# A change to a kernel

A Trainium2 kernel in raw Bass. Each change is traced through the code before it is run; then its result is given, and at the end why.

## The inputs

From the reference program:

~~~python
kernel_name = 'mk_recurrent_d1_jaxref_r8_2b962f'
~~~

The reference program's inputs, by name, type and shape:

~~~text
L0_attn_x: float32 [16, 256, 128]
L0_attn_wq: float32 [32, 4, 4]
L0_attn_wk: float32 [32, 4, 4]
L0_attn_wv: float32 [32, 4, 4]
L0_attn_wi: float32 [4, 384]
L0_attn_bi: float32 [4]
L0_attn_wf: float32 [4, 384]
L0_attn_bf: float32 [4]
L0_attn_ln_w: float32 [128]
L0_ffn_router_w: float32 [128, 8]
L0_ffn_router_b: float32 [8]
L0_ffn_w1: float32 [8, 128, 1024]
L0_ffn_b1: float32 [8, 1024]
L0_ffn_w2: float32 [8, 512, 128]
L0_ffn_b2: float32 [8, 128]
~~~

## The kernel

This version passes the check below. Parts that the changes do not touch are left out, as marked.

~~~python
import itertools
from contextlib import ExitStack
import concourse.bass as bass
from concourse import mybir
F32 = mybir.dt.float32
F32R = mybir.dt.float32r
BF16 = mybir.dt.bfloat16
I32 = mybir.dt.int32
ALU = mybir.AluOpType
ACT = mybir.ActivationFunctionType
AX = mybir.AxisListType
P = 128
def mlstm_moe_block(nc, x, wq, wk, wv, wi, bi, wf, bf, ln_w, router_w, router_b, w1, b1, w2, b2, out):
    B, S, D = x.shape
    NTOK = B * S
    T = NTOK // P
    NH = bi.shape[0]
    DH = D // NH
    DA = DH + 1
    E = w1.shape[0]
    H2 = w1.shape[2]
    HID = H2 // 2
    HC = HID // P
    R = B * NH
    NBLK = T + E - 1
    NX = 4
    CH = 3
    DW = D + 1
    assert NBLK % CH == 0 and S == 2 * P and D == P and R == 64
    NCH = NBLK // CH
    XG = 8
    TG = T // XG
    NV = (T + 2) // 3
    DVE_VL = (3, 5, 7, 8, 10)
    GS = 8
    FORGET = 3
    PICK_BANK = (2, 3, 3, 4)
    PICK_COL = (0, 0, S, 0)
    NBS = B // 4
    RIGHTS = {0: ((1, 0), (1, 1)), 1: ((1, 2), (1, 3))}
    RIGHTS.update({b: ((2 + (b - 2) // 4, (b - 2) % 4),) for b in range(2, 4 * (NBS - 1) - 2)})
    NEG = -1.0e30
    GROUPS = [(0, 4), (4, 4), (8, 4), (12, 4)]
    NPC = 8
    TP = T // NPC
    NSTEPS = 25
    GAMMA_AT = (9, 18, 27, 34)
    SCAT_AT = [t * 14 // T for t in range(T)]
    GT = 8
    EPS_LN = 1e-5
    EPS_N = 1e-8
    NL = E + 2 * NH
    VL = D + NL
    BIG = 3.0e38
    xs_dram = nc.dram_tensor("xs_sorted", (NBLK * P, DW), F32).ap()
    y_dram = nc.dram_tensor("y_tokens", (NTOK, D), F32).ap()
    nrow_dram = nc.dram_tensor("negated_rows", (E, H2), F32).ap()
# ... lines 58 to 61 left out
    with ctx:
        def sb(name, shape, dt=F32):
            return ctx.enter_context(nc.sbuf_tensor(name, shape, dt))
        def sem(name):
            return ctx.enter_context(nc.semaphore(name))
# ... lines 67 to 74 left out
        xsT = sb("xsT", [P, 2, D])
        w2_sb = sb("w2_sb", [P, E * HC * D])
        xs_sb = sb("xs_sb", [P, NX, CH, DW])
        ident = sb("ident", [P, P])
# ... lines 79 to 81 left out
        zeros = sb("zeros", [P, S])
# ... lines 83 to 96 left out
        NR = 64
# ... lines 98 to 106 left out
        rmax = sb("rmax", [P, T])
        oh = sb("oh", [P, E, T], BF16)
        ohc = sb("ohc", [P, E * T + 1], BF16)
        rank = sb("rank", [P, E * T + E + 1])
        pos3 = sb("pos3", [P, E, T])
        ecount_i = sb("ecount_i", [P, E], I32)
        epad_i = sb("epad_i", [P, E], I32)
        epad = sb("epad", [P, E])
        eend = sb("eend", [P, E])
        edelta = sb("edelta", [P, E])
        posf = sb("posf", [P, T])
        pos = sb("pos", [P, T], I32)
# ... lines 119 to 126 left out
        left = sb("left", [P, 4, S], BF16)
        sel = sb("sel", [P, NBS, S], BF16)
        lmask = sb("lmask", [P, 2, 4])
# ... lines 130 to 137 left out
        q_all = x_sb[:, :, :].rearrange("p t d -> p (t d)")
# ... lines 139 to 162 left out
        head_bank = ctx.enter_context(nc.psum_tensor("head_bank", [P, NH, 512], F32))
        bank = [ctx.enter_context(nc.psum_tensor(f"bank{i}", [P, 512], F32)) for i in (0, 1, 6, 7)]
        bank[2:2] = [head_bank[:, h, :] for h in range(NH)]
        xT_bank = [bank[i] for i in (0, 1, 6, 7)]
        NQA = 6
        s_x = [sem(f"s_x{i}") for i in range(XG)]
        s_small = sem("s_small")
        s_const = sem("s_const")
# ... lines 171 to 198 left out
        s_dm = sem("s_dm")
        s_sc = sem("s_sc")
        s_cm = sem("s_cm")
        s_o = sem("s_o")
        s_oe = sem("s_oe")
        s_xs = [sem(f"s_xs{i}") for i in range(NX)]
        s_xsp = sem("s_xsp")
        s_xse = sem("s_xse")
# ... lines 207 to 247 left out
        s_pick = sem("s_pick")
        s_picked = sem("s_picked")
        s_seld = sem("s_seld")
        s_qed = sem("s_qed")
        s_lf1 = sem("s_lf1")
        s_sel = sem("s_sel")
        s_rank = sem("s_rank")
# ... lines 255 to 259 left out
        s_pz = sem("s_pz")
        s_q = sem("s_q")
        s_qe = sem("s_qe")
# ... lines 263 to 271 left out
        s_xone = sem("s_xone")
        s_xr = sem("s_xr")
        s_gamma = sem("s_gamma")
        NSMALL = 7
# ... lines 276 to 348 left out
            def normalised(g):
                pool.wait_ge(s_rsq, g + 1)
                for t in (GS * g + 3, GS * g + 6, GS * g + 7):
                    pool.tensor_scalar(xn[:, t, :], x_sb[:, t, :], rstd[:, t:t + 1], nmr[:, t:t + 1],
                                       ALU.mult, ALU.add).then_inc(s_xnp, 1)
# ... lines 354 to 417 left out
        def _(act):
# ... lines 419 to 424 left out
            def rsqrt_start(g):
                gt = slice(GS * g, GS * (g + 1))
                act.wait_ge(s_var, g + 1)
                act.activation(ra[:, gt], veps[:, gt], ACT.Sqrt).then_inc(s_y0, 1)
            def normalised(g):
                act.wait_ge(s_rsq, g + 1)
                for t in (GS * g + 1, GS * g + 2, GS * g + 5):
                    act.activation(xn[:, t, :], x_sb[:, t, :], ACT.Identity, scale=rstd[:, t:t + 1],
                                   bias=nmr[:, t:t + 1]).then_inc(s_xna, 1)
            def xT_copy(q):
                act.wait_ge(s_xT, q + 1)
                act.activation(xnT[:, q * 512:(q + 1) * 512], xT_bank[q % 4][:, :], ACT.Copy).then_inc(s_xTe, 1)
            def evac_vl(c):
                n = min(3, T - 3 * c)
                act.wait_ge(s_vl, c + 1)
                src = bank[2 + c % 4][:, 0:n * VL].rearrange("p (t c) -> p t c", c=VL)
                act.activation(lgt[:, 3 * c:3 * c + n, :], src[:, :, D:VL], ACT.Copy)
                act.activation(u_all[:, 3 * c:3 * c + n, :, 1:DH],
                               src[:, :, 0:D].rearrange("p t (h d) -> p t h d", h=NH)[:, :, :, 0:DH - 1], ACT.Copy).then_inc(s_vla, 1)
# ... lines 444 to 476 left out
            def evac_q(c):
                act.wait_ge(s_q, c + 1)
                act.activation(q_all[:, c * 512:(c + 1) * 512], xT_bank[c % 4][:, :], ACT.Copy).then_inc(s_qe, 1)
            act.wait_ge(s_f, 1)
            act.activation(f_abs, f_tok, ACT.Abs).then_inc(s_e, 1)
# ... lines 482 to 487 left out
            act.wait_ge(s_gg2, 1)
            act.activation(gs[:, 0, :], bank[5][0:R, 0:S], ACT.Copy).then_inc(s_gs, 1)
            act.wait_ge(s_grest, 1)
            act.activation(gs[:, 1, :], grest, ACT.Copy).then_inc(s_gs, 1)
            evac_q(4)
            evac_q(5)
            def pick_copy(j, n):
                act.wait_ge(s_picked, j + 1)
                act.activation(sel[:, j:j + n, :].rearrange("p j s -> p (j s)"), bank[2 + j][:, 0:n * S], ACT.Copy).then_inc(s_sel, 1)
            def right_rows(j, h):
                act.activation(right[:, h, j, :], sel[:, j, :], ACT.Identity, scale=rmask[:, 0, h:h + 1],
                               bias=rmask[:, 1, h:h + 1]).then_inc(s_rt, 1)
# ... lines 500 to 502 left out
            right_rows(0, 2)
            right_rows(0, 3)
            pick_copy(1, 2)
            act.wait_ge(s_sel, 2)
            def forget_row():
                act.wait_ge(s_fd, 1)
                act.activation(fdiff, fdiff, ACT.Exp).then_inc(s_flr, 1)
            def decay(b, m):
                act.wait_ge(s_ld, 3 * b + m + 1)
                if b >= 2:
                    act.wait_ge(s_cm, 2 * (b - 1))
                act.activation(dm[:, b % 2, :, m, :], bank[(3 * b + m) % 2][:, :].rearrange("p (h t) -> p h t", h=NH),
                               ACT.Exp).then_inc(s_dm, 1)
            def evac_u(b):
                act.wait_ge(s_ut, b + 1)
                if b >= 1:
                    act.wait_ge(s_o, b)
                act.activation(uTs[:, :], bank[6][:, 0:S], ACT.Copy).then_inc(s_ute, 1)
            def outputs(b):
                act.wait_ge(s_o, b + 1)
                if b == FORGET:
                    act.activation(tm[:, :, :], bank[7][:, 3 * P:3 * P + 2 * R].rearrange("p (k r) -> p k r", k=2), ACT.Copy).then_inc(s_tm, 1)
                act.activation(u_all[:, 2 * b:2 * b + 2, :, 0:DH],
                               bank[7][:, 0:2 * D].rearrange("p (k h d) -> p k h d", k=2, h=NH), ACT.Copy).then_inc(s_oe, 1)
            def copy_w(j):
                e = act.value_load(bexp_i[0:1, j:j + 1], min_val=0, max_val=E - 1)
                if j >= 3:
                    act.wait_ge(s_h, j - 2)
                act.activation(wc[:, j % 3, HID:H2], w1_sb[:, bass.ds(e, 1), HID:H2], ACT.Copy).then_inc(s_wc, 1)
            def evac_xs(j):
                act.wait_ge(s_xsp, j + 1)
                if j >= 2:
                    act.wait_ge(s_h, j - 1)
                act.activation(xsT[0:P - 1, j % 2, :], bank[4 if j else 0][0:P - 1, 0:P], ACT.Copy).then_inc(s_xse, 1)
            def gate(j):
                act.wait_ge(s_hg, j + 1)
                if j >= 2:
                    act.wait_ge(s_uu, j - 1)
                act.activation(sg[:, j % 2, :, :].rearrange("p c t -> p (c t)"), bank[2 * (j % 2) + 1][:, :],
                               ACT.Sigmoid).then_inc(s_th, 1)
            for b in range(2):
                for m in range(3):
                    decay(b, m)
            for b in range(B):
                if b == B - 1:
                    act.wait_ge(s_cm, 2 * (B - 1))
                    gate(0)
                if b + 2 < B:
                    decay(b + 2, 0)
                evac_u(b)
                if b + 2 < B:
                    decay(b + 2, 1)
                    decay(b + 2, 2)
                outputs(b)
                if b == 0:
                    act.wait_ge(s_seld, 1)
                for j, h in RIGHTS.get(b, ()):
                    right_rows(j, h)
                if b == 1:
                    forget_row()
                if b == B - 2:
                    act.wait_ge(s_xone, 1)
                    evac_xs(0)
                    act.preload_act_table_set("sigmoid_and_others")
                if b == B - 4:
                    act.wait_ge(s_sub, 16 * E)
                    act.wait_ge(s_b1, 16)
                    act.wait_ge(s_bexp, 1)
                    copy_w(0)
                if b == B - 3:
                    copy_w(1)
            for j in range(NBLK + 2):
                if j + 1 < NBLK:
                    evac_xs(j + 1)
                if 1 <= j < NBLK - 1:
                    copy_w(j + 1)
                if 1 <= j < NBLK:
                    gate(j)
                if j >= 2:
                    act.wait_ge(s_yb, j - 1)
                    if j >= 4:
                        act.wait_ge(s_ye, j - 3)
                    act.activation(sy[:, j % 2, :], yb[:, j % 2, :], ACT.Sigmoid).then_inc(s_sy, 1)
            for g in range(NPC):
                act.wait_ge(s_sum, g + 1)
                act.activation(yg[:, g * TP:(g + 1) * TP, :], bank[g][:, :].rearrange("p (t d) -> p t d", d=D), ACT.Copy).then_inc(s_fina, 1)
        @block.vector
        def _(dve):
            chain = [0]
            def link(ins, fill=None):
                chain[0] += 1
                ins.then_inc(s_chain, 1)
                if fill:
                    nxt = next(fill, None)
                    if nxt is not None:
                        chain[0] += 1
                        nxt.then_inc(s_chain, 1)
                dve.wait_ge(s_chain, chain[0])
            def rsqrt_steps(v, n):
                a, b, y, y2 = ra[:, 0:n], rb_[:, 0:n], ry[:, 0:n], ry2[:, 0:n]
                yield dve.tensor_scalar(a.bitcast(I32), v.bitcast(I32), 1, None, ALU.logical_shift_right)
                yield dve.tensor_scalar(y.bitcast(I32), a.bitcast(I32), -1.0, float(0x5F3759DF), ALU.mult, ALU.add)
                for _ in range(3):
                    yield dve.tensor_tensor(a, y, y, ALU.mult)
                    yield dve.scalar_tensor_tensor(b, a, -0.5, v, ALU.mult, ALU.mult)
                    yield dve.scalar_tensor_tensor(y2, b, 1.5, y, ALU.add, ALU.mult)
                    y, y2 = y2, y
                return y
            def stats_of(g, t0, t1):
                for t in range(GS * g + t0, GS * g + t1):
                    if t % TG == 0:
                        dve.wait_ge(s_x[t // TG], 16)
                    last = dve.bn_stats(stats[:, t, :], x_sb[:, t, :])
                return last
            def variance(g):
                gt = slice(GS * g, GS * (g + 1))
                for t in range(GS * g, GS * (g + 1)):
                    last = dve.bn_aggr(mv[:, t, :], stats[:, t, :])
                link(last)
                dve.tensor_scalar(veps[:, gt], mv[:, gt, 1], EPS_LN, None, ALU.add).then_inc(s_var, 1)
            def newton(g):
                gt = slice(GS * g, GS * (g + 1))
                dve.wait_ge(s_var, g + 1)
                dve.wait_ge(s_y0, g + 1)
                link(dve.reciprocal(ry[:, gt], ra[:, gt]))
                link(dve.tensor_tensor(rb_[:, gt], ry[:, gt], ry[:, gt], ALU.mult))
                link(dve.scalar_tensor_tensor(ry2[:, gt], rb_[:, gt], -0.5, veps[:, gt], ALU.mult, ALU.mult))
                link(dve.scalar_tensor_tensor(rstd[:, gt], ry2[:, gt], 1.5, ry[:, gt], ALU.add, ALU.mult))
                dve.scalar_tensor_tensor(nmr[:, gt], mv[:, gt, 0], -1.0, rstd[:, gt], ALU.mult, ALU.mult).then_inc(s_rsq, 1)
                dve.wait_ge(s_rsq, g + 1)
            def normalised(g):
                for t in (GS * g, GS * g + 4):
                    dve.tensor_scalar(xn[:, t, :], x_sb[:, t, :], rstd[:, t:t + 1], nmr[:, t:t + 1],
                                      ALU.mult, ALU.add).then_inc(s_xn, 1)
            def evac_vl(c):
                n = min(3, T - 3 * c)
                dve.wait_ge(s_vl, c + 1)
                src = bank[2 + c % 4][:, 0:n * VL].rearrange("p (t c) -> p t c", c=VL)
                dve.tensor_copy(lgt[:, 3 * c:3 * c + n, :], src[:, :, D:VL])
                dve.tensor_copy(u_all[:, 3 * c:3 * c + n, :, 1:DH],
                                src[:, :, 0:D].rearrange("p t (h d) -> p t h d", h=NH)[:, :, :, 0:DH - 1]).then_inc(s_vld, 1)
            dve.memset(b2_sb[:, :, :], 0.0).then_inc(s_pz, 1)
            dve.memset(dflat[:, 1536:2304], 0.0).then_inc(s_pz, 1)
            dve.memset(ohc[:, 0:1], 0.0).then_inc(s_pz, 1)
            for g in range(T // GS):
                if g >= 1:
                    link(stats_of(g, GS // 2, GS))
                else:
# ... lines 651 to 661 left out
            for x in range(2):
                dve.tensor_reduce(rmask[:, 1 - x, :], cells[:, :, 3 * x:3 * x + 3, :].rearrange("p i g h -> p h i g"), AX.XY, ALU.add).then_inc(s_ind, 1)
                dve.tensor_reduce(lmask[:, x, :], cells[:, :, 3 * x:3 * x + 3, :], AX.XY, ALU.add).then_inc(s_ind, 1)
            evac_vl(7)
            evac_vl(8)
# ... lines 667 to 677 left out
            def route():
                yield dve.tensor_tensor(lg[:, :, :], lgt[:, :, 0:E], rb_sb[:, 0:E].unsqueeze(1).to_broadcast([P, T, E]), ALU.add)
                yield dve.tensor_reduce(rmax[:, :], lg[:, :, :], AX.X, ALU.max)
                yield dve.tensor_tensor(r1[:, :, :], lg[:, :, :], rmax[:, :].unsqueeze(2).to_broadcast([P, T, E]), ALU.is_equal)
                yield dve.tensor_tensor(lg[:, :, :], r1[:, :, :], desc8[:, :].unsqueeze(1).to_broadcast([P, T, E]), ALU.mult)
                yield dve.tensor_reduce(rmax[:, :], lg[:, :, :], AX.X, ALU.max)
# ... lines 684 to 701 left out
            dve.wait_ge(s_ns, 1)
            dve.scalar_tensor_tensor(nrest, mm, -1.0, ns[:, 0, :], ALU.mult, ALU.subtract).then_inc(s_nrest, 1)
            dve.wait_ge(s_gs, 1)
            dve.tensor_tensor(grest, bank[5][0:R, 0:S], gs[:, 0, :], ALU.subtract).then_inc(s_grest, 1)
            dve.wait_ge(s_nrest, 1)
            dve.tensor_copy(ns[:, 1, :], nrest).then_inc(s_ns, 1)
            dve.wait_ge(s_ns, 2)
            dve.tensor_tensor(ns[:, 2, :], nrest, ns[:, 1, :], ALU.subtract).then_inc(s_ns, 1)
            dve.wait_ge(s_gs, 2)
            dve.wait_ge(s_grest, 1)
            dve.tensor_tensor(gs[:, 2, :], grest, gs[:, 1, :], ALU.subtract).then_inc(s_gs, 1)
            dve.tensor_tensor(oh[:, :, :], rmax[:, :].unsqueeze(1).to_broadcast([P, E, T]),
                              desc8[:, :].unsqueeze(2).to_broadcast([P, E, T]), ALU.is_equal).then_inc(s_oh, 1)
            dve.wait_ge(s_oh, 1)
            dve.wait_ge(s_pz, 3)
            dve.tensor_tensor_scan(ohc[:, 1:E * T + 1], oh[:, :, :].rearrange("p e t -> p (e t)"),
                                   zeros[:, 0:E * T], 0.0, ALU.add, ALU.add).then_inc(s_ohc, 1)
            dve.wait_ge(s_ind, 4)
            dve.wait_ge(s_sel, 1)
            dve.tensor_scalar(left[:, 0, :], sel[:, 0, :], lmask[:, 0, 0:1], lmask[:, 1, 0:1], ALU.mult, ALU.add).then_inc(s_lfd, 1)
            for h in range(2):
                dve.tensor_scalar(right[:, h, 0, :], sel[:, 0, :], rmask[:, 0, h:h + 1], rmask[:, 1, h:h + 1],
                                  ALU.mult, ALU.add).then_inc(s_rtd, 1)
            dve.wait_ge(s_cs, 1)
            dve.wait_ge(s_mm, 1)
            dve.tensor_tensor(fdiff, bank[5][R:P, 0:S], mm, ALU.subtract).then_inc(s_fd, 1)
            dve.wait_ge(s_picked, 3)
            dve.tensor_copy(sel[:, 3, :], bank[4][:, 0:S]).then_inc(s_seld, 1)
            dve.tensor_scalar(left[:, 1, :], sel[:, 0, :], lmask[:, 0, 1:2], lmask[:, 1, 1:2], ALU.mult, ALU.add).then_inc(s_lf1, 1)
            def evac_q(c):
                dve.wait_ge(s_q, c + 1)
                dve.tensor_copy(q_all[:, c * 512:(c + 1) * 512], xT_bank[c % 4][:, :]).then_inc(s_qed, 1)
            dve.wait_ge(s_cnt, 1)
            dve.tensor_copy(rank[:, :], bank[7][:, 0:E * T + E + 1]).then_inc(s_rank, 1)
            evac_q(NQA)
            upto = rank[:, E * T:E * T + E + 1]
            dve.wait_ge(s_rank, 1)
            link(dve.scalar_tensor_tensor(ecount_i[:, :], upto[:, 1:E + 1], float(P - 1), upto[:, 0:E], ALU.add, ALU.subtract))
            link(dve.tensor_scalar(epad_i[:, :], ecount_i[:, :], 7, 7, ALU.logical_shift_right, ALU.logical_shift_left))
            link(dve.tensor_copy(epad[:, :], epad_i[:, :]))
            link(dve.tensor_tensor_scan(eend[:, :], epad[:, :], zeros[:, 0:E], 0.0, ALU.add, ALU.add))
            link(dve.tensor_tensor(edelta[:, :], eend[:, :], epad[:, :], ALU.subtract))
            link(dve.tensor_tensor(edelta[:, :], edelta[:, :], upto[:, 0:E], ALU.subtract))
            def positions():
                yield dve.tensor_tensor(pos3[:, :, :], rank[:, 0:E * T].rearrange("p (e t) -> p e t", e=E),
                                        edelta[:, :].unsqueeze(2).to_broadcast([P, E, T]), ALU.add)
                yield dve.tensor_tensor(pos3[:, :, :], pos3[:, :, :], oh[:, :, :], ALU.mult)
                yield dve.tensor_reduce(posf[:, :], pos3[:, :, :].rearrange("p e t -> p t e"), AX.X, ALU.add)
                dve.tensor_copy(pos[:, :], posf[:, :]).then_inc(s_pos, 1)
            def experts_of_blocks():
                yield dve.tensor_tensor(bcmp[:, :, :], blk_start[:, :].unsqueeze(2).to_broadcast([P, NBLK, E]),
                                        eend[:, :].unsqueeze(1).to_broadcast([P, NBLK, E]), ALU.is_ge)
                yield dve.tensor_reduce(bexp[:, :], bcmp[:, :, :], AX.X, ALU.add)
                yield dve.tensor_scalar(bexp[:, :], bexp[:, :], float(E - 1), None, ALU.min)
                dve.tensor_copy(bexp_i[:, :], bexp[:, :]).then_inc(s_bexp, 1)
                yield dve.tensor_tensor(vend[:, :], edelta[:, :], upto[:, 1:E + 1], ALU.add)
                yield dve.tensor_tensor(bcmp[:, :, :], blk_pos[:, :].unsqueeze(2).to_broadcast([P, NBLK, E]),
                                        vend[:, :].unsqueeze(1).to_broadcast([P, NBLK, E]), ALU.is_ge)
                yield dve.tensor_reduce(past[:, :], bcmp[:, :, :], AX.X, ALU.add)
                yield dve.tensor_tensor(past[:, :], past[:, :], bexp[:, :], ALU.subtract)
                yield dve.tensor_scalar(past_i[:, :], past[:, :], float(NTOK), None, ALU.mult)
            def copy_w(j):
                e = dve.value_load(bexp_i[0:1, j:j + 1], min_val=0, max_val=E - 1)
                if j >= 3:
                    dve.wait_ge(s_h, j - 2)
                dve.tensor_copy(wc[:, j % 3, 0:HID], w1_sb[:, bass.ds(e, 1), 0:HID]).then_inc(s_wv, 1)
            def weigh(b):
                dve.wait_ge(s_sc, b + 1)
                if b >= 2:
                    dve.wait_ge(s_ut, b - 1)
                for m0, m1 in ((0, 2), (2, 3)):
                    dve.wait_ge(s_dm, 3 * b + m1)
                    dve.tensor_tensor(cm[:, b % 2, :, m0:m1, :], dm[:, b % 2, :, m0:m1, :],
                                      head_bank[:, :, m0 * P:m1 * P].rearrange("p h (m t) -> p h m t", t=P), ALU.mult).then_inc(s_cm, 1)
            def left_rows(b):
                if b >= 4:
                    dve.wait_ge(s_ld, 3 * (b - 3))
                dve.tensor_scalar(left[:, b % 4, :], sel[:, b // 4, :], lmask[:, 0, b % 4:b % 4 + 1],
                                  lmask[:, 1, b % 4:b % 4 + 1], ALU.mult, ALU.add).then_inc(s_lf, 1)
            def last_columns(b):
                dve.wait_ge(s_oe, b + 2)
                rows = u_all[:, 2 * b:2 * b + 4, :, :]
                dve.tensor_reduce(rows[:, :, :, DH], rows[:, :, :, 1:DH], AX.X, ALU.add).then_inc(s_lc, 1)
            def attention():
                blocks = experts_of_blocks()
                for place in positions():
                    link(place)
                left_rows(2)
                for b in range(B):
                    weigh(b)
                    if b == 0:
                        evac_q(NQA + 1)
                    if b == 0:
                        dve.wait_ge(s_sel, 2)
                        dve.wait_ge(s_seld, 1)
                    if b + 3 < B:
                        left_rows(b + 3)
# ... lines 799 to 805 left out
                        dve.wait_ge(s_sub, 16 * E)
                        dve.wait_ge(s_b1, 16)
                        copy_w(0)
                    if b == B - 3:
                        copy_w(1)
                product(0)
                last_columns(B - 2)
            def normalise(g):
                b0, nb = GROUPS[g]
                nt = 2 * nb
                n = nt * NH
                uv = u_all[:, 2 * b0:2 * b0 + nt, :, 1:DA]
                rs = u_all[:, 2 * b0:2 * b0 + nt, :, 0]
                dve.wait_ge(s_lc, (b0 + nb) // 2)
                sq = sqs[g % 2]
                halves = [(i * nt // 2, (i + 1) * nt // 2) for i in range(2)]
                if g >= 2:
                    dve.wait_ge(s_gam, g - 1)
                for a, b in halves:
                    yield dve.tensor_tensor(sq[:, a:b, :, :], uv[:, a:b, :, :], uv[:, a:b, :, :], ALU.mult)
                for a, b in halves:
                    yield dve.tensor_reduce(ssum[:, a * NH:b * NH], sq[:, a:b, :, :], AX.X, ALU.add)
                dve.wait_ge(s_tm, 1)
                d4 = den[:, 0:n].rearrange("p (b k h) -> p b k h", k=2, h=NH)
                yield dve.scalar_tensor_tensor(den[:, 0:n].rearrange("p (t h) -> p t h", h=NH), rs, -1.0, rs, ALU.mult, ALU.max)
                yield dve.tensor_tensor(d4, d4, tm[:, :, :].rearrange("p k (h b) -> p b k h", h=NH)[:, b0:b0 + nb, :, :], ALU.max)
                yield dve.tensor_scalar(den[:, 0:n], den[:, 0:n], EPS_N, None, ALU.add)
                yield dve.reciprocal(rden[:, 0:n], den[:, 0:n])
                yield dve.scalar_tensor_tensor(ssum[:, 0:n], ssum[:, 0:n], 1.0 / DH, rden[:, 0:n], ALU.mult, ALU.mult)
                yield dve.tensor_tensor(ssum[:, 0:n], ssum[:, 0:n], rden[:, 0:n], ALU.mult)
                yield dve.tensor_scalar(veps[:, 0:n], ssum[:, 0:n], EPS_LN, None, ALU.add)
                y = yield from rsqrt_steps(veps[:, 0:n], n)
                yield dve.tensor_tensor(coef[:, 0:n], y, rden[:, 0:n], ALU.mult)
                for a, b in halves:
                    yield dve.tensor_tensor(sq[:, a:b, :, :], uv[:, a:b, :, :],
                                            coef[:, a * NH:b * NH].rearrange("p (t h) -> p t h", h=NH).unsqueeze(3).to_broadcast([P, b - a, NH, DH]),
                                            ALU.mult)
            def normalise_all(groups):
                for g in groups:
                    yield from normalise(g)
            def step(steps, count=1):
                for _ in range(count):
                    dve.wait_ge(s_norm, norms[0])
                    ins = next(steps, None)
                    if ins is None:
                        return False
                    norms[0] += 1
                    ins.then_inc(s_norm, 1)
                return True
            norms = [0]
            def finish():
                for g in range(NPC):
                    ts = slice(g * TP, (g + 1) * TP)
                    y = yg[:, ts, :]
                    hd = "p t (h d) -> p t h d"
                    dve.wait_ge(s_yg[g], 16)
                    dve.wait_ge(s_gam, len(GROUPS))
                    dve.tensor_tensor(y.rearrange(hd, h=NH), y.rearrange(hd, h=NH), u_all[:, ts, :, 1:DA],
                                      ALU.mult).then_inc(s_prod, 1)
            def product(j):
                dve.wait_ge(s_th, j + 1)
                dve.wait_ge(s_h, j + 1)
                if j >= 2:
                    dve.wait_ge(s_yp, j - 1)
                flat = "p c t -> p (c t)"
                dve.tensor_tensor(uT[:, j % 2, :, :].rearrange(flat), bank[2 * (j % 2)][:, :], sg[:, j % 2, :, :].rearrange(flat),
                                  ALU.mult).then_inc(s_uu, 1)
            def add_bias(j):
                e = dve.value_load(bexp_i[0:1, j:j + 1], min_val=0, max_val=E - 1)
                dve.wait_ge(s_yp, j + 1)
                if j >= 2:
                    dve.wait_ge(s_ye, j - 1)
                dve.tensor_tensor(yb[:, j % 2, :].unsqueeze(1), bank[6 + j % 2][:, 0:D].unsqueeze(1), b2_sb[:, bass.ds(e, 1), :], ALU.add).then_inc(s_yb, 1)
            def silu(j):
                dve.wait_ge(s_yb, j + 1)
                dve.wait_ge(s_sy, j + 1)
                c = j // CH - 2
                if c >= 0 and j % CH == 0:
                    dve.wait_ge(s_yst[c % NX], 16 * CH * (c // NX + 1))
                dve.tensor_tensor(ys_sb[:, (j // CH) % 2, j % CH, :], sy[:, j % 2, :], yb[:, j % 2, :], ALU.mult).then_inc(s_ye, 1)
            def token_index(c):
                dve.wait_ge(s_xs[c % NX], 16 * (c // NX + 1))
                dve.tensor_tensor(idx[:, CH * c:CH * (c + 1)], xs_sb[:, c % NX, :, D].bitcast(I32), past_i[:, CH * c:CH * (c + 1)],
                                  ALU.bitwise_or).then_inc(s_idx, 1)
            attention()
            dve.wait_ge(s_w2, 32)
            normals = normalise_all(range(len(GROUPS)))
            for j in range(NBLK + 2):
                if 1 <= j < NBLK - 1:
                    copy_w(j + 1)
                    step(normals)
                if 1 <= j < NBLK:
                    product(j)
                    step(normals)
                if j % CH == 1 and j < NBLK:
                    token_index(j // CH)
                if 1 <= j <= NBLK:
# ... lines 903 to 910 left out
        def _(pe):
            def keep_warm(n, b):
                for _ in range(n):
                    pe.matmul(bank[b][:, 0:S], zeros[:, 0:P], zeros[:, :], start=True, stop=True)
            def transposes(q):
                if q >= 4:
                    pe.wait_ge(s_xTe, q - 3)
                if q in (2, 4):
                    keep_warm(1, (0, 1, 6, 7)[q % 4])
                pe.wait_ge(s_xn, q + 1)
                pe.wait_ge(s_xna, 3 * (q // 2) + (3 if q % 2 else 2))
                pe.wait_ge(s_xnp, 3 * (q // 2) + (3 if q % 2 else 1))
                for i in range(4):
                    last = pe.transpose(xT_bank[q % 4][:, i * P:(i + 1) * P], xn[:, 4 * q + i, :], ident[:, :])
                last.then_inc(s_xT, 1)
            def vl_free(c):
                if c in DVE_VL:
                    pe.wait_ge(s_vld, DVE_VL.index(c) + 1)
                else:
                    pe.wait_ge(s_vla, c - len([i for i in DVE_VL if i < c]) + 1)
            def values(q):
                pe.wait_ge(s_xTe, q + 1)
                for t in range(4 * q, 4 * q + 4):
                    c = t // 3
                    if t % 3 == 0 and c >= 4:
                        vl_free(c - 4)
                    last = pe.matmul(bank[2 + c % 4][:, t % 3 * VL:(t % 3 + 1) * VL], xnT[:, t * P:(t + 1) * P], wvl[:, :],
                                     start=True, stop=True)
                    if t % 3 == 2 or t == T - 1:
                        last.then_inc(s_vl, 1)
# ... lines 941 to 960 left out
            def queries(c):
                if c >= 4:
                    pe.wait_ge(s_qe, c - 3)
                else:
                    pe.wait_ge(s_xTe, T // 4)
                pe.matmul(xT_bank[c % 4][:, :], wqk[:, :], xnT[:, c * 512:(c + 1) * 512], start=True, stop=True).then_inc(s_q, 1)
# ... lines 967 to 986 left out
            for j in range(NBS):
# ... lines 988 to 990 left out
                if j != 1:
                    last.then_inc(s_picked, 1)
            pe.wait_ge(s_oh, 1)
            pe.wait_ge(s_ohc, 1)
            pe.wait_ge(s_qe, 4)
            pe.matmul(bank[7][:, 0:E * T], tril[:, :], oh[:, :, :].rearrange("p e t -> p (e t)"), start=True, stop=False)
            pe.matmul(bank[7][:, 0:E * T], ones_bf[:, :], ohc[:, 0:E * T], start=False, stop=True)
            pe.matmul(bank[7][:, E * T:E * T + E + 1], ones_bf[:, :], ohc[:, 0:E * T + 1:T], start=True, stop=True).then_inc(s_cnt, 1)
            queries(6)
            def rowsT(j):
                if j % CH == 0:
                    pe.wait_ge(s_xs[j // CH % NX], 16 * (j // CH // NX + 1))
                if j >= 1:
                    pe.wait_ge(s_xse, j)
                pe.transpose(bank[4 if j else 0][:, 0:P], xs_sb[:, j // CH % NX, j % CH, 0:D], ident[:, :]).then_inc(s_xsp, 1)
            def log_decay(b, m):
                n = 3 * b + m
                j = b // 4
                s0 = P if m == 2 else 0
                t0 = P if m >= 1 else 0
                if n >= 2:
                    pe.wait_ge(s_dm, n - 1)
                if m == 0:
                    if b == 0:
                        pe.wait_ge(s_lfd, 1)
                        pe.wait_ge(s_rtd, 2)
                    elif b == 1:
                        pe.wait_ge(s_lf1, 1)
                    else:
                        pe.wait_ge(s_lf, b - 1)
                    pe.wait_ge(s_rt, NH * (j + 1) - 2)
                if m != 1:
                    pe.matmul(bank[n % 2][:, :], ident_bf[:, :], maskn[:, :, :].rearrange("p h t -> p (h t)"), start=True, stop=False)
                pe.matmul(bank[n % 2][:, :], left[:, b % 4, s0:s0 + P], right[:, :, j, t0:t0 + P],
                          start=(m == 1), stop=True).then_inc(s_ld, 1)
            def scores(b):
                if b // 2 < NQA:
                    pe.wait_ge(s_qe, b // 2 + 1)
                else:
                    pe.wait_ge(s_qed, b // 2 - NQA + 1)
                if b >= 1:
                    pe.wait_ge(s_cm, 2 * b)
                for k in range(2):
                    for h in range(NH):
                        hs = slice(h * DH, (h + 1) * DH)
                        last = pe.matmul(head_bank[:, h, 2 * k * P:(2 + k) * P], xnT[hs, b * S + k * P:b * S + (k + 1) * P],
                                         q_all[hs, b * S + k * P:(b + 1) * S], start=True, stop=True)
                last.then_inc(s_sc, 1)
            def values_sum(b):
                if b >= 1:
                    pe.wait_ge(s_ute, b)
                else:
                    pe.wait_ge(s_qed, 1)
                for k in range(2):
                    pe.wait_ge(s_cm, 2 * b + k + 1)
                    for h in range(NH):
                        last = pe.matmul(bank[6][h * DH:(h + 1) * DH, k * P:S], u_all[:, 2 * b + k, h, 0:DH],
                                         cm[:, b % 2, h, 2 * k:2 + k, :].rearrange("p m t -> p (m t)"),
                                         start=(k == 0), stop=(k == 1))
                last.then_inc(s_ut, 1)
            def token_rows(b):
                pe.wait_ge(s_ute, b + 1)
                if b >= 1:
                    pe.wait_ge(s_oe, b)
                else:
                    pe.wait_ge(s_qed, 2)
                if b == FORGET:
                    pe.wait_ge(s_flr, 1)
                    for k in range(2):
                        pe.transpose(bank[7][:, 3 * P + k * R:3 * P + (k + 1) * R], fdiff[:, k * P:(k + 1) * P], ident[R:P, R:P])
                for k in range(2):
                    last = pe.transpose(bank[7][:, k * P:(k + 1) * P], uTs[:, k * P:(k + 1) * P], ident[:, :])
                last.then_inc(s_o, 1)
            def hidden(j):
                pe.wait_ge(s_xse, j + 1)
                pe.wait_ge(s_wc, j + 1)
                if j >= 2:
                    pe.wait_ge(s_uu, j - 1)
                for k, done in ((1, s_hg), (0, s_h)):
                    if k == 0:
                        pe.wait_ge(s_wv, j + 1)
                    for c in range(HC):
                        m = (k * HC + c) * P
                        last = pe.matmul(bank[2 * (j % 2) + k][:, c * P:(c + 1) * P], wc[:, j % 3, m:m + P],
                                         xsT[:, j % 2, :], start=True, stop=True)
                    last.then_inc(done, 1)
            def down(j, e):
                pe.wait_ge(s_uu, j + 1)
                if j >= 2:
                    pe.wait_ge(s_yb, j - 1)
                for c in range(HC):
                    last = pe.matmul(bank[6 + j % 2][:, 0:D], uT[:, j % 2, c, :], w2_sb[:, bass.ds(e * (HC * D) + c * D, D)],
                                     start=(c == 0), stop=(c == HC - 1))
                last.then_inc(s_yp, 1)
            pe.wait_ge(s_maskc, 3)
            pe.wait_ge(s_uones, 1)
            pe.wait_ge(s_qe, 6)
            log_decay(0, 0)
            log_decay(0, 1)
            pe.wait_ge(s_sel, 2)
            pe.wait_ge(s_seld, 1)
            pe.wait_ge(s_grest, 1)
            pe.wait_ge(s_fd, 1)
            scores(0)
            log_decay(0, 2)
            pe.wait_ge(s_rank, 1)
            queries(7)
            for m in range(3):
                log_decay(1, m)
            for b in range(B):
                if b + 1 < B:
                    scores(b + 1)
                else:
                    pe.wait_ge(s_xone, 1)
                    hidden(0)
                if b + 2 < B:
                    log_decay(b + 2, 0)
                values_sum(b)
                if b + 2 < B:
                    log_decay(b + 2, 1)
                    log_decay(b + 2, 2)
                if b == B - 2:
                    pe.wait_ge(s_dm, 3 * B)
                    rowsT(0)
                if b == B - 1:
                    pe.wait_ge(s_cm, 2 * B)
                    rowsT(1)
                token_rows(b)
            pe.wait_ge(s_w2, 32)
            pe.wait_ge(s_bexp, 1)
            for j in range(1, NBLK + 1):
                if j + 1 < NBLK:
                    rowsT(j + 1)
                if j < NBLK:
                    hidden(j)
                if j == 1:
                    pe.wait_ge(s_ute, B)
                if j == 2:
                    pe.wait_ge(s_oe, B)
                if j >= 1:
                    down(j - 1, pe.value_load(bexp_i[0:1, j - 1:j], min_val=0, max_val=E - 1))
# ... lines 1132 to 1138 left out
            for g in range(NPC):
                pe.wait_ge(s_prod, g + 1)
                pe.matmul(bank[g][:, :], ident[:, :], yg[:, g * TP:(g + 1) * TP, :], start=False, stop=True).then_inc(s_sum, 1)
_INS = ["L0_attn_x", "L0_attn_wq", "L0_attn_wk", "L0_attn_wv", "L0_attn_wi", "L0_attn_bi", "L0_attn_wf", "L0_attn_bf",
        "L0_attn_ln_w", "L0_ffn_router_w", "L0_ffn_router_b", "L0_ffn_w1", "L0_ffn_b1", "L0_ffn_w2", "L0_ffn_b2"]
def kernel(**inputs):
# ... lines 1145 to 1150 left out
    for name in _INS:
        a = _np.ascontiguousarray(inputs[name])
        arrays[f"in_{name}"] = a
        args.append(nc.dram_tensor(f"in_{name}", a.shape, _mybir.dt.from_np(a.dtype), kind="ExternalInput").ap())
    shape = tuple(inputs["L0_attn_x"].shape)
    out = nc.dram_tensor("out_x", shape, _mybir.dt.float32, kind="ExternalOutput").ap()
# ... lines 1157 to 1160 left out
~~~

## The check

Each version is built for the chip and then run in the instruction-level simulator with its race detector on. The run must end, and the outputs must be finite and agree with the reference within bounds. A version can fail by a data race, a semaphore race, a deadlock, NaN or inf, wrong values, a read of memory that it has not written, or a refusal by the build. The simulator fills memory that was never written with NaN and refuses most reads of bytes that still belong to an earlier tile.

## Change 1, to the kernel above

~~~diff
--- before.py
+++ after.py
@@ -37,8 +37,8 @@
     PICK_BANK = (2, 3, 3, 4)
     PICK_COL = (0, 0, S, 0)
     NBS = B // 4
-    RIGHTS = {0: ((1, 0), (1, 1)), 1: ((1, 2), (1, 3))}
-    RIGHTS.update({b: ((2 + (b - 2) // 4, (b - 2) % 4),) for b in range(2, 4 * (NBS - 1) - 2)})
+    RIGHTS = {0: ((1, 2), (1, 3))}
+    RIGHTS.update({b: ((2 + (b - 1) // 4, (b - 1) % 4),) for b in range(1, 4 * (NBS - 2) + 1)})
     NEG = -1.0e30
     GROUPS = [(0, 4), (4, 4), (8, 4), (12, 4)]
     NPC = 8
@@ -107,12 +107,12 @@
         rmax = sb("rmax", [P, T])
         oh = sb("oh", [P, E, T], BF16)
         ohc = sb("ohc", [P, E * T + 1], BF16)
-        rank = sb("rank", [P, E * T + E + 1])
+        upto = sb("upto", [P, E + 1])
         pos3 = sb("pos3", [P, E, T])
         ecount_i = sb("ecount_i", [P, E], I32)
         epad_i = sb("epad_i", [P, E], I32)
         epad = sb("epad", [P, E])
-        eend = sb("eend", [P, E])
+        eend = sb("eend", [P, E + 1])
         edelta = sb("edelta", [P, E])
         posf = sb("posf", [P, T])
         pos = sb("pos", [P, T], I32)
@@ -164,7 +164,8 @@
         bank = [ctx.enter_context(nc.psum_tensor(f"bank{i}", [P, 512], F32)) for i in (0, 1, 6, 7)]
         bank[2:2] = [head_bank[:, h, :] for h in range(NH)]
         xT_bank = [bank[i] for i in (0, 1, 6, 7)]
-        NQA = 6
+        def rows_bank(j):
+            return bank[4][:, 0:P] if j >= 2 else bank[7][:, (2 + j) * P:(3 + j) * P]
         s_x = [sem(f"s_x{i}") for i in range(XG)]
         s_small = sem("s_small")
         s_const = sem("s_const")
@@ -248,7 +249,6 @@
         s_pick = sem("s_pick")
         s_picked = sem("s_picked")
         s_seld = sem("s_seld")
-        s_qed = sem("s_qed")
         s_lf1 = sem("s_lf1")
         s_sel = sem("s_sel")
         s_rank = sem("s_rank")
@@ -503,6 +503,8 @@
             right_rows(0, 2)
             right_rows(0, 3)
             pick_copy(1, 2)
+            act.wait_ge(s_picked, 3)
+            act.activation(sel[:, 3, :], bank[4][:, 0:S], ACT.Copy).then_inc(s_seld, 1)
             act.wait_ge(s_sel, 2)
             def forget_row():
                 act.wait_ge(s_fd, 1)
@@ -533,51 +535,65 @@
                 act.wait_ge(s_xsp, j + 1)
                 if j >= 2:
                     act.wait_ge(s_h, j - 1)
-                act.activation(xsT[0:P - 1, j % 2, :], bank[4 if j else 0][0:P - 1, 0:P], ACT.Copy).then_inc(s_xse, 1)
+                act.activation(xsT[0:P - 1, j % 2, :], bank[4][0:P - 1, 0:P], ACT.Copy).then_inc(s_xse, 1)
+            def first_xs():
+                act.wait_ge(s_xone, 1)
+                act.wait_ge(s_xsp, 2)
+                act.activation(xsT[0:P - 1, :, :].rearrange("p j t -> p (j t)"), bank[7][0:P - 1, 2 * P:4 * P], ACT.Copy).then_inc(s_xse, 2)
             def gate(j):
                 act.wait_ge(s_hg, j + 1)
                 if j >= 2:
                     act.wait_ge(s_uu, j - 1)
                 act.activation(sg[:, j % 2, :, :].rearrange("p c t -> p (c t)"), bank[2 * (j % 2) + 1][:, :],
                                ACT.Sigmoid).then_inc(s_th, 1)
-            for b in range(2):
-                for m in range(3):
-                    decay(b, m)
+            decay(0, 0)
+            decay(0, 1)
+            evac_q(6)
+            decay(0, 2)
+            right_rows(1, 0)
+            decay(1, 0)
+            evac_q(7)
+            decay(1, 1)
+            decay(1, 2)
+            right_rows(1, 1)
             for b in range(B):
                 if b == B - 1:
                     act.wait_ge(s_cm, 2 * (B - 1))
                     gate(0)
                 if b + 2 < B:
                     decay(b + 2, 0)
+                if b == B - 2:
+                    first_xs()
                 evac_u(b)
                 if b + 2 < B:
                     decay(b + 2, 1)
                     decay(b + 2, 2)
-                outputs(b)
-                if b == 0:
+                if b + 1 < B:
+                    outputs(b)
+                if b == 5:
                     act.wait_ge(s_seld, 1)
                 for j, h in RIGHTS.get(b, ()):
                     right_rows(j, h)
                 if b == 1:
                     forget_row()
                 if b == B - 2:
-                    act.wait_ge(s_xone, 1)
-                    evac_xs(0)
                     act.preload_act_table_set("sigmoid_and_others")
-                if b == B - 4:
+                if b == B - 6:
                     act.wait_ge(s_sub, 16 * E)
                     act.wait_ge(s_b1, 16)
                     act.wait_ge(s_bexp, 1)
                     copy_w(0)
-                if b == B - 3:
-                    copy_w(1)
-            for j in range(NBLK + 2):
+                if B - 6 < b < B - 3:
+                    copy_w(b - B + 6)
+            for j in range(1, NBLK + 2):
                 if j + 1 < NBLK:
                     evac_xs(j + 1)
-                if 1 <= j < NBLK - 1:
+                if 2 <= j < NBLK - 1:
                     copy_w(j + 1)
                 if 1 <= j < NBLK:
                     gate(j)
+                if j == 1:
+                    outputs(B - 1)
                 if j >= 2:
                     act.wait_ge(s_yb, j - 1)
                     if j >= 4:
@@ -644,6 +660,7 @@
             dve.memset(b2_sb[:, :, :], 0.0).then_inc(s_pz, 1)
             dve.memset(dflat[:, 1536:2304], 0.0).then_inc(s_pz, 1)
             dve.memset(ohc[:, 0:1], 0.0).then_inc(s_pz, 1)
+            dve.memset(eend[:, 0:1], 0.0).then_inc(s_pz, 1)
             for g in range(T // GS):
                 if g >= 1:
                     link(stats_of(g, GS // 2, GS))
@@ -725,32 +742,25 @@
             dve.wait_ge(s_cs, 1)
             dve.wait_ge(s_mm, 1)
             dve.tensor_tensor(fdiff, bank[5][R:P, 0:S], mm, ALU.subtract).then_inc(s_fd, 1)
-            dve.wait_ge(s_picked, 3)
-            dve.tensor_copy(sel[:, 3, :], bank[4][:, 0:S]).then_inc(s_seld, 1)
-            dve.tensor_scalar(left[:, 1, :], sel[:, 0, :], lmask[:, 0, 1:2], lmask[:, 1, 1:2], ALU.mult, ALU.add).then_inc(s_lf1, 1)
-            def evac_q(c):
-                dve.wait_ge(s_q, c + 1)
-                dve.tensor_copy(q_all[:, c * 512:(c + 1) * 512], xT_bank[c % 4][:, :]).then_inc(s_qed, 1)
+            rank = bank[7][:, 0:E * T]
             dve.wait_ge(s_cnt, 1)
-            dve.tensor_copy(rank[:, :], bank[7][:, 0:E * T + E + 1]).then_inc(s_rank, 1)
-            evac_q(NQA)
-            upto = rank[:, E * T:E * T + E + 1]
-            dve.wait_ge(s_rank, 1)
+            dve.wait_ge(s_pz, 4)
+            link(dve.tensor_copy(upto[:, :], bank[7][:, E * T:E * T + E + 1]))
             link(dve.scalar_tensor_tensor(ecount_i[:, :], upto[:, 1:E + 1], float(P - 1), upto[:, 0:E], ALU.add, ALU.subtract))
             link(dve.tensor_scalar(epad_i[:, :], ecount_i[:, :], 7, 7, ALU.logical_shift_right, ALU.logical_shift_left))
             link(dve.tensor_copy(epad[:, :], epad_i[:, :]))
-            link(dve.tensor_tensor_scan(eend[:, :], epad[:, :], zeros[:, 0:E], 0.0, ALU.add, ALU.add))
-            link(dve.tensor_tensor(edelta[:, :], eend[:, :], epad[:, :], ALU.subtract))
-            link(dve.tensor_tensor(edelta[:, :], edelta[:, :], upto[:, 0:E], ALU.subtract))
+            link(dve.tensor_tensor_scan(eend[:, 1:E + 1], epad[:, :], zeros[:, 0:E], 0.0, ALU.add, ALU.add))
+            link(dve.tensor_tensor(edelta[:, :], eend[:, 0:E], upto[:, 0:E], ALU.subtract))
             def positions():
-                yield dve.tensor_tensor(pos3[:, :, :], rank[:, 0:E * T].rearrange("p (e t) -> p e t", e=E),
-                                        edelta[:, :].unsqueeze(2).to_broadcast([P, E, T]), ALU.add)
+                dve.tensor_tensor(pos3[:, :, :], rank.rearrange("p (e t) -> p e t", e=E),
+                                  edelta[:, :].unsqueeze(2).to_broadcast([P, E, T]), ALU.add).then_inc(s_rank, 1)
+                dve.wait_ge(s_rank, 1)
                 yield dve.tensor_tensor(pos3[:, :, :], pos3[:, :, :], oh[:, :, :], ALU.mult)
                 yield dve.tensor_reduce(posf[:, :], pos3[:, :, :].rearrange("p e t -> p t e"), AX.X, ALU.add)
                 dve.tensor_copy(pos[:, :], posf[:, :]).then_inc(s_pos, 1)
             def experts_of_blocks():
                 yield dve.tensor_tensor(bcmp[:, :, :], blk_start[:, :].unsqueeze(2).to_broadcast([P, NBLK, E]),
-                                        eend[:, :].unsqueeze(1).to_broadcast([P, NBLK, E]), ALU.is_ge)
+                                        eend[:, 1:E + 1].unsqueeze(1).to_broadcast([P, NBLK, E]), ALU.is_ge)
                 yield dve.tensor_reduce(bexp[:, :], bcmp[:, :, :], AX.X, ALU.add)
                 yield dve.tensor_scalar(bexp[:, :], bexp[:, :], float(E - 1), None, ALU.min)
                 dve.tensor_copy(bexp_i[:, :], bexp[:, :]).then_inc(s_bexp, 1)
@@ -786,11 +796,10 @@
                 blocks = experts_of_blocks()
                 for place in positions():
                     link(place)
+                dve.tensor_scalar(left[:, 1, :], sel[:, 0, :], lmask[:, 0, 1:2], lmask[:, 1, 1:2], ALU.mult, ALU.add).then_inc(s_lf1, 1)
                 left_rows(2)
                 for b in range(B):
                     weigh(b)
-                    if b == 0:
-                        evac_q(NQA + 1)
                     if b == 0:
                         dve.wait_ge(s_sel, 2)
                         dve.wait_ge(s_seld, 1)
@@ -806,10 +815,9 @@
                         dve.wait_ge(s_sub, 16 * E)
                         dve.wait_ge(s_b1, 16)
                         copy_w(0)
-                    if b == B - 3:
-                        copy_w(1)
+                    if B - 4 < b < B - 1:
+                        copy_w(b - B + 4)
                 product(0)
-                last_columns(B - 2)
             def normalise(g):
                 b0, nb = GROUPS[g]
                 nt = 2 * nb
@@ -892,10 +900,13 @@
             normals = normalise_all(range(len(GROUPS)))
             for j in range(NBLK + 2):
                 if 1 <= j < NBLK - 1:
-                    copy_w(j + 1)
+                    if j >= 2:
+                        copy_w(j + 1)
                     step(normals)
                 if 1 <= j < NBLK:
                     product(j)
+                    if j == 1:
+                        last_columns(B - 2)
                     step(normals)
                 if j % CH == 1 and j < NBLK:
                     token_index(j // CH)
@@ -1000,9 +1011,9 @@
             def rowsT(j):
                 if j % CH == 0:
                     pe.wait_ge(s_xs[j // CH % NX], 16 * (j // CH // NX + 1))
-                if j >= 1:
+                if j >= 3:
                     pe.wait_ge(s_xse, j)
-                pe.transpose(bank[4 if j else 0][:, 0:P], xs_sb[:, j // CH % NX, j % CH, 0:D], ident[:, :]).then_inc(s_xsp, 1)
+                pe.transpose(rows_bank(j), xs_sb[:, j // CH % NX, j % CH, 0:D], ident[:, :]).then_inc(s_xsp, 1)
             def log_decay(b, m):
                 n = 3 * b + m
                 j = b // 4
@@ -1024,10 +1035,7 @@
                 pe.matmul(bank[n % 2][:, :], left[:, b % 4, s0:s0 + P], right[:, :, j, t0:t0 + P],
                           start=(m == 1), stop=True).then_inc(s_ld, 1)
             def scores(b):
-                if b // 2 < NQA:
-                    pe.wait_ge(s_qe, b // 2 + 1)
-                else:
-                    pe.wait_ge(s_qed, b // 2 - NQA + 1)
+                pe.wait_ge(s_qe, b // 2 + 1)
                 if b >= 1:
                     pe.wait_ge(s_cm, 2 * b)
                 for k in range(2):
@@ -1040,7 +1048,7 @@
                 if b >= 1:
                     pe.wait_ge(s_ute, b)
                 else:
-                    pe.wait_ge(s_qed, 1)
+                    pe.wait_ge(s_qe, 7)
                 for k in range(2):
                     pe.wait_ge(s_cm, 2 * b + k + 1)
                     for h in range(NH):
@@ -1053,7 +1061,7 @@
                 if b >= 1:
                     pe.wait_ge(s_oe, b)
                 else:
-                    pe.wait_ge(s_qed, 2)
+                    pe.wait_ge(s_qe, 8)
                 if b == FORGET:
                     pe.wait_ge(s_flr, 1)
                     for k in range(2):
@@ -1102,28 +1110,31 @@
                     scores(b + 1)
                 else:
                     pe.wait_ge(s_xone, 1)
+                    pe.wait_ge(s_dm, 3 * B)
                     hidden(0)
                 if b + 2 < B:
                     log_decay(b + 2, 0)
+                if b == B - 2:
+                    pe.wait_ge(s_oe, B - 2)
+                    rowsT(0)
+                    rowsT(1)
                 values_sum(b)
                 if b + 2 < B:
                     log_decay(b + 2, 1)
                     log_decay(b + 2, 2)
-                if b == B - 2:
-                    pe.wait_ge(s_dm, 3 * B)
-                    rowsT(0)
-                if b == B - 1:
-                    pe.wait_ge(s_cm, 2 * B)
-                    rowsT(1)
-                token_rows(b)
+                if b + 1 < B:
+                    token_rows(b)
             pe.wait_ge(s_w2, 32)
             pe.wait_ge(s_bexp, 1)
             for j in range(1, NBLK + 1):
+                if j == 1:
+                    pe.wait_ge(s_cm, 2 * B)
                 if j + 1 < NBLK:
                     rowsT(j + 1)
                 if j < NBLK:
                     hidden(j)
                 if j == 1:
+                    token_rows(B - 1)
                     pe.wait_ge(s_ute, B)
                 if j == 2:
                     pe.wait_ge(s_oe, B)
~~~

### Trace

1. Hunks, in order.
 - RIGHTS: right-row schedule.
 - `rank` buffer dropped, `upto` [P, E+1] added, `eend` one column wider.
 - NQA dropped. `rows_bank` puts rows 0 and 1 in bank[7] columns 256:512 and the rest in bank[4].
 - `s_qed` removed.
 - ACT: copies sel[:,3], adds `first_xs`, takes evac_q(6) and (7), moves right rows, moves copy_w to b=10,11,12, delays outputs(15) to j=1.
 - DVE: one more `s_pz` memset, rank read straight from PSUM, left[:,1] moved, copy_w(1),(2) at b=13,14, last_columns(14) at j=1.
 - PE: rowsT, scores, values_sum, token_rows and both main loops get changed waits.

2. Constants. R=64 and NH=4 give B=16; S=256 gives T=32 and NBS=4. The router names fit E=8, so NBLK=39, divisible by 3, and E*T+E+1=265.

3. Does RIGHTS still cover every row in order? On ACT the order is (0,2),(0,3), then (1,0),(1,1) before the loop, (1,2),(1,3) at b=0, and b=1..8 give (2,0)..(2,3),(3,0)..(3,3). `s_rt` reaches 14. log_decay asks for `NH * (j + 1) - 2`: 2, 6, 10, 14. log_decay(4) is issued at PE trip 2 and its 6 is reached at ACT trip 0; log_decay(8) at trip 6 needs trip 4; log_decay(12) at trip 10 needs trip 8. The counts line up with no cycle. sel[:,3] is first used at b=5, after `act.wait_ge(s_seld, 1)`.

4. sel[:,3] from bank[4]. `s_picked` is not incremented at j=1, so 3 means j=3 is finished, and the ACT copy waits for it. PE overwrites the head banks in scores(0) only after `s_sel` 2, `s_seld` 1, `s_grest` and `s_fd`. DVE waits for `s_seld` at b=0. Each reader of sel[:,3] has a wait.

5. Rank in PSUM. bank[7] columns 0:265 are written by the count matmuls, which signal `s_cnt`. DVE copies `upto`, later adds bank[7][:,0:256] with edelta, and increments `s_rank` on that add. PE's next write to bank[7] is queries(7), behind `pe.wait_ge(s_rank, 1)`. queries(6) writes bank[6] and log_decay(0,*) banks 0 and 1. The add has one PSUM input and one SBUF input, which VectorE permits. No printed engine touches bank[7] in that interval.

6. Arithmetic. eend[0]=0 by a memset behind `dve.wait_ge(s_pz, 4)`, and the scan fills eend[1..8]. The old edelta was eend[e]-epad[e]-upto[e]; eend[e]-epad[e] is the new eend[:,0:E] entry. experts_of_blocks reads 1:E+1. vend still reads `upto`, in SBUF as before. Values are equal. The printed `s_pz` increments are all on VectorE's FIFO queue, so the older wait for 3 still means the ohc memset.

7. Queries 6 and 7 on ACT. evac_q(6) raises `s_qe` to 7, evac_q(7) to 8. Build-up: PE issues queries(6), log_decay(0,0),(0,1), scores(0), log_decay(0,2), then after `s_rank` queries(7) and log_decay(1,*). ACT runs decay(0,0),(0,1), evac 6, decay(0,2), decay(1,0), evac 7, decay(1,1),(1,2). decay(1,0) needs `s_ld` 4, which needs `s_lf1`. DVE issues that after positions, needing nothing later from ACT. log_decay(1,2) needs `s_dm` 4, already given by decay(1,0). No cycle. values_sum(0) writes bank[6] after `s_qe` 7, and token_rows(0) writes bank[7] after 8. scores(14) needs 8.
 The q_all chunks overlay x_sb. PE issued the queries after `s_xTe` 8, hence after all x_sb normalising reads.

8. Rows 0 and 1 in bank[7]. At PE trip 14, `pe.wait_ge(s_oe, B - 2)` =14 means outputs(13) has read bank[7]. rowsT(0) and rowsT(1) then write columns 256:512. first_xs waits for `s_xsp` 2 and reads them. Could token_rows(14) write bank[7] during that read? It waits for `s_ute` 15, incremented by evac_u(14), which ACT issues after first_xs; ScalarE is strict FIFO, so the read is over. values_sum(14) writes bank[6]. This collision is excluded.

9. first_xs shapes: 127 partitions by 256 on both sides, and `then_inc(s_xse, 2)`. hidden(0) needs 1, hidden(1) 2. The Trainium skill gives compute increments as 1, while DMA increments are larger. Whether 2 is refused on an activation is not shown; it stays a small risk. evac_xs(2) brings 3, as rowsT(3) expects with `s_xse, j`.

10. Is bank[4] free for rowsT(2)? At j=1 `pe.wait_ge(s_cm, 2 * B)` =32 ends weigh(15)'s reads. The same wait covers banks 2 and 3 for hidden(1). hidden(0) uses banks 1 and 0 after `s_dm` 48. gate(1) follows `s_hg` 2, hence `s_cm` 32 as well.

11. Tail. PE j=1: rowsT(2), hidden(1), token_rows(15) with `s_ute` 16 and `s_oe` 15, then down(0). ACT: gate(0), evac_u(15), evac_xs(2) with `s_xsp` 3 and `s_h` 1, gate(1), outputs(15) with `s_o` 16. DVE: product(0), two normals steps, product(1), last_columns(14) with `s_oe` 16. Each wait is met by an earlier item on its producer. down(0) writes bank[6] after `s_ute` 16; down(1) writes bank[7] after `s_oe` 16. The last normalise group waits for `s_lc` 8, so its data includes tiles 28..31.

12. copy_w. ACT fills slots 0,1,2 at b=10,11,12, DVE slots 1,2 at b=13,14, and both resume with copy_w(3) at j=2 behind `s_h` 1. No index is skipped or repeated. Does the ACT wait for `s_bexp` at b=10 close a cycle? decay(12) is already done, so DVE can run through weigh(12); its own copy_w(0) on bexp_i does not come later than that by the printed context. The exact stepping of the expert generator is left out.

13. The first normals step now precedes outputs(15). It reads u_all tiles 0..3 and writes `sqs`. If `sqs` shared bytes with cm, values_sum(15) could still be reading them. The declaration is left out, so nothing is concluded. product(1) waits for `s_h` 2, behind values_sum(15) on PE, whose matmuls complete in order.

14. Table sets: the last Exp decay is at b=13, before the sigmoid preload at b=14; later evac_u and outputs use Copy, which is in every set.

15. Weighing. No printed line yields a fault. The riskiest new access is first_xs reading bank[7] beside token_rows(14), closed by `pe.wait_ge(s_ute, b + 1)`. Residual risks are the increment of 2 and unseen aliases of `sqs` and `wc`. The forecast is that the version should pass.

Verdict before the run: it passes the check (chance of passing: 79 in 100).

### Result

The version passed the check.

## Why change 1 passed

A near version failed with a data race:

~~~text
PsumBankConflict: PSUM bank conflict (core 0): Activation READ(bank7) and the earlier PE WRITE(bank7) both use PSUM bank 7, partitions 0-31, and nothing orders them: the earlier instruction is PE instruction #470 and engine Activation is only synchronized with PE instructions through #469.
Prior Instruction I-5049 :  PE Matmult out=[dt.float32@bank7_set+384:[[512, 128], [1, 128]]] in=[dt.float32@ident_set:[[128, 128], [1, 128]], dt.float32@xs_sb_set+129:[[1548, 128], [1, 128]]] start_tensor_calc=True stop_tensor_calc=True is_transpose=True tile_size=(128, 128) tile_position=(0, 0)  update:S[s_xsp]++1
[cut]
~~~

From that version to this one:

~~~diff
--- before.py
+++ after.py
@@ -536,5 +536,9 @@
                 if j >= 2:
                     act.wait_ge(s_h, j - 1)
-                act.activation(xsT[0:P - 1, j % 2, :], rows_bank(j)[0:P - 1, :], ACT.Copy).then_inc(s_xse, 1)
+                act.activation(xsT[0:P - 1, j % 2, :], bank[4][0:P - 1, 0:P], ACT.Copy).then_inc(s_xse, 1)
+            def first_xs():
+                act.wait_ge(s_xone, 1)
+                act.wait_ge(s_xsp, 2)
+                act.activation(xsT[0:P - 1, :, :].rearrange("p j t -> p (j t)"), bank[7][0:P - 1, 2 * P:4 * P], ACT.Copy).then_inc(s_xse, 2)
             def gate(j):
                 act.wait_ge(s_hg, j + 1)
@@ -560,7 +564,5 @@
                     decay(b + 2, 0)
                 if b == B - 2:
-                    act.wait_ge(s_xone, 1)
-                    evac_xs(0)
-                    evac_xs(1)
+                    first_xs()
                 evac_u(b)
                 if b + 2 < B:
~~~

The easiest place to break is PSUM bank 7 around `rowsT(0)` and `rowsT(1)`. `rows_bank` puts them in columns 256:384 and 384:512 of that one bank, and PE issues them back to back, because `s_xse` is now awaited only for `j >= 3`.

`first_xs` runs `act.wait_ge(s_xsp, 2)` before its single read of `bank[7][0:P - 1, 2 * P:4 * P]`, so both transposes have completed. `then_inc(s_xse, 2)` keeps the later counts right.

The near version called `evac_xs(0)` and `evac_xs(1)`. The first waited only for `s_xsp` 1, so its read of bank 7 could meet the second transpose. The message shows this: the earlier write is at `bank7_set+384` from `xs_sb_set+129`, which is row block 1, PE #470, while Activation was synchronized only through #469, likely `rowsT(0)`. The columns are disjoint. The deciding rule, stated by the message and by the Trainium skill's PSUM page, is that two engines must be ordered per bank and 32-partition quadrant, not per address.

On the other sides, `pe.wait_ge(s_oe, B - 2)` ends the read by `outputs(13)` before the transposes. `token_rows(14)` waits for `s_ute` 15, which ACT's in-order queue raises after `first_xs`.

On a chip. No chip run of this version is shown, and a pass in the simulator leaves that open.

The trace in hindsight. The forecast was right. Step 8 decided it: it has `first_xs` wait for `s_xsp` 2 after both transposes, and excludes the write by `token_rows(14)`. It did not ask what a wait for 1 would expose, and step 15 ranked the `token_rows(14)` pair as the riskiest, while the near run failed on `rowsT(1)`. 

The result settles step 9's doubt: build and simulator accept the increment of 2 on an activation. It also shows that the `sqs` aliasing left open in step 13 caused no reported race. Steps 12 and 13 rested partly on left-out lines, and step 2 took E=8 from names.

To carry over. When two PE writes are packed into different columns of one PSUM bank and issued back to back, check that the other engine's first read of that bank waits for the last of the writes, not only for the one whose columns it reads.
